# A change to a kernel

A Trainium2 kernel in raw Bass. Each change is traced through the code before it is run; then its result is given, and at the end why.

## The inputs

From the reference program:

~~~python
kernel_name = 'mk_flamingo_gated_d1_seqx_r4_f5d297'
~~~

The reference program's inputs, by name, type and shape:

~~~text
x: float32 [4, 512, 512]
ctx_512: float32 [4, 512, 128]
g_xattn: float32 [1]
g_ffn: float32 [1]
L0_xattn_W: float32 [1, 256]
L0_xattn_b: float32 [1]
L0_ffn_w1: float32 [1408, 512]
L0_ffn_w2: float32 [1408, 512]
L0_ffn_w3: float32 [512, 1408]
~~~

## The kernel

This version passes the check below. Parts that the changes do not touch are left out, as marked.

~~~python
import math
from contextlib import ExitStack
import concourse.bass as bass
from concourse import mybir
ALU = mybir.AluOpType
ACT = mybir.ActivationFunctionType
F32 = mybir.dt.float32
F16 = mybir.dt.float16
AX_X = mybir.AxisListType.X
P = 128
BANK = 512
LN_EPS = 1e-5
# ... lines 13 to 17 left out
def flamingo_gated_ffn(nc, x, ctx_in, g_xattn, g_ffn, W, b, w1, w2, w3, out):
    B, N, D = x.shape
    DC = ctx_in.shape[2]
    H = w1.shape[0]
    T = B * N // P
    TB = N // P
    KD = D // P
    KH = H // P
# ... lines 26 to 33 left out
    w_t = [w1.rearrange("(t p) d -> p t d", p=P), w2.rearrange("(t p) d -> p t d", p=P),
# ... lines 35 to 47 left out
    SGROUPS = [(0, 1), (1, 2), (2, 4), (4, 8), (8, 12), (12, 16)]
    SGROUP = [n for n, (lo, hi) in enumerate(SGROUPS) for _ in range(lo, hi)]
# ... lines 50 to 55 left out
    PIECES = [[(0, 3), (3, 6), (6, 9), (9, 11)], [(0, 3), (3, 6), (6, 9), (9, 11)],
# ... lines 57 to 81 left out
    with es:
# ... lines 83 to 89 left out
        minus_half = sb("minus_half", [P, 4])
# ... lines 91 to 98 left out
        t04 = sb("t04", [P, 1])
# ... lines 100 to 111 left out
        raw = [raw_room[:, :].rearrange("p (t d) -> p t d", d=D), raw2[:, 0:KH * D].rearrange("p (t d) -> p t d", d=D),
# ... lines 113 to 135 left out
        ln1 = sb("ln1", [P, T, 2])
        ln1_r = sb("ln1_r", [P, T])
        slope = sb("slope", [P, T])
        th_sum = sb("th_sum", [P, T])
        th_neg = sb("th_neg", [P, T])
        slope_mean = sb("slope_mean", [P, T])
# ... lines 142 to 147 left out
        ln1_ve = sb("ln1_ve", [P, T])
# ... lines 149 to 172 left out
        X_FLOOR = QUANT_EPS * math.sqrt(RMS_EPS * LN_EPS)
        H_FLOOR = QUANT_EPS * math.sqrt(RMS_EPS)
        X_SQUARE = math.sqrt((1.0 + RMS_EPS) / D)
        X_EPS = math.sqrt(RMS_EPS * LN_EPS) / X_SQUARE
# ... lines 177 to 186 left out
        w_in = [[sem(f"w_in{w}_{i}") for i in range(4)] for w in range(3)]
# ... lines 188 to 191 left out
        t_ready = sem("t_ready")
# ... lines 193 to 221 left out
        stats1 = sem("stats1")
        slopes = sem("slopes")
# ... lines 224 to 266 left out
        def _(sp):
            def load_x(i):
                sp.dma_start(c_all[:, i, 0:D], x_t[i]).then_inc(x_in[i], 16)
            def load_w(w, k):
                lo, hi = PIECES[w][k]
                sp.dma_start(raw[w][:, lo:hi, :], w_t[w][:, lo:hi, :]).then_inc(w_in[w][k], 16)
            def load_ctx(n):
                if n == B - 1:
                    sp.wait_ge(w_q_pool, count(CONV_POOL, 2, 0))
                sp.dma_start(ctx_sb[n], ctx_t[n]).then_inc(ctx_ld[n], 16)
# ... lines 277 to 282 left out
            def turn_w3(r):
                sp.wait_ge(w3_clip, r + 1)
                sp.dma_start_transpose(w3T[:, r, :, :], w3q[:, r, :]).then_inc(w3_in[r], 16)
            def turn_x(i):
                sp.wait_ge(xq_done, i + 1)
                if i >= XT:
                    sp.wait_ge(up_ps, i - XT + 1)
                sp.dma_start_transpose(xqT[:, i % XT, :, :], xq[:, i % XQ, :]).then_inc(xT_in[i % XQ], 16)
            def turn_h(t):
# ... lines 292 to 296 left out
                    sp.wait_ge(wT_ps, NG)
                if t == 2:
                    sp.wait_ge(s_summed, len(LATE))
                if t >= HT:
                    sp.wait_ge(y_ps, t - HT + 1)
                sp.dma_start_transpose(hqT[:, t % HT, :, :], hq[:, t % HQ, :]).then_inc(hT_in[t % HQ], 16)
            def store(t):
                sp.wait_ge(out_done[t % OUTS], t // OUTS + 1)
                sp.dma_start(out_t[t], out_ring[:, t % OUTS, :]).then_inc(out_st[t % OUTS], 16)
            def store_half(n):
                t = T - 1
                c = slice(n * HALF, (n + 1) * HALF)
                sp.wait_ge(out_done[t % OUTS], t // OUTS + 1 + n)
                sp.dma_start(out_t[t][:, c], out_ring[:, t % OUTS, c]).then_inc(out_st[t % OUTS], 16)
            load_ctx(0)
            load_x(0)
            load_w(0, 0)
            load_w(0, 1)
            load_w(0, 2)
            load_w(0, 3)
            load_x(1)
            load_ctx(1)
            load_w(1, 0)
            load_w(1, 1)
            load_w(1, 2)
            load_w(1, 3)
            load_x(2)
            load_x(3)
            load_w(2, 0)
            load_w(2, 1)
            load_w(2, 2)
            load_w(2, 3)
            load_x(4)
            load_x(5)
            load_w_wide()
            load_ctx(2)
            load_x(6)
            load_x(7)
            load_x(8)
# ... lines 336 to 394 stand in the diff
            store_half(0)
            store_half(1)
            for s in range(OUTS):
                sp.wait_ge(out_st[s], 16 * (len(range(s, T, OUTS)) + ((T - 1) % OUTS == s)))
        @block.gpsimd
        def _(pool):
            g = nc.gpsimd
            chain = [0]
            def link(ins):
                chain[0] += 1
                ins.then_inc(smalls_p, 1)
                pool.wait_ge(smalls_p, chain[0])
            g.memset(ones[:, :], 1.0).then_inc(consts, 1)
            link(g.memset(ident32[:, :], 0.0))
            g.affine_select(out=ident32[:, :], in_=ident32[:, :], compare_op=ALU.not_equal, fill=1.0,
                            base=0, pattern=[[-1, P]], channel_multiplier=1).then_inc(consts, 1)
            link(g.memset(ident16[:, :], 0.0))
            g.affine_select(out=ident16[:, :], in_=ident16[:, :], compare_op=ALU.not_equal, fill=1.0,
                            base=0, pattern=[[-1, P]], channel_multiplier=1).then_inc(consts, 1)
            g.memset(c_all[:, :, D:D + 1], X_FLOOR)
            g.memset(c_all[:, :, D + 1:D + 2], X_EPS).then_inc(consts, 1)
            link(g.memset(minus_half[:, :], -0.5))
            def hidden_floors():
# ... lines 418 to 433 stand in the diff
                pool.wait_ge(stats1, hi)
                pool.wait_ge(th_negs, n + 1)
                g.tensor_tensor(x1_mean[:, c], ln1[:, c, 0], th_neg[:, c], ALU.subtract).then_inc(x_means, 1)
            def affine_x(i):
                pool.wait_ge(icepts, UNIT[i] + 1)
                g.tensor_scalar(c_all[:, i, 0:D], c_all[:, i, 0:D], slope[:, i:i + 1], icept[:, i:i + 1], ALU.mult,
                                ALU.add).then_inc(affine_pool, 1)
            def step_x(u):
                lo, hi = UNITS[u]
                c = slice(lo, hi)
                pool.wait_ge(x_sq_done, hi)
                pool.wait_ge(x_topped, u + 1)
                link(g.tensor_tensor(rnorm[:, c], x1_sq[:, c], minus_half[:, 0:hi - lo], ALU.pow))
                g.tensor_tensor(x_step[:, 0, c], x_top[:, c], rnorm[:, c], ALU.mult).then_inc(x_stepped, 1)
            def dequant_gate(u):
                lo, hi = UNITS[u]
                pool.wait_ge(w_factored, 1)
                pool.wait_ge(x_stepped, u + 1)
                g.tensor_scalar(deq[:, 0, lo:hi], x_step[:, 0, lo:hi], w_deq[:, 0, :], None, ALU.mult).then_inc(dequants, 1)
            def dequant_up(u):
                lo, hi = UNITS[u]
                pool.wait_ge(w_factored, 2)
                pool.wait_ge(x_stepped, u + 1)
                g.tensor_scalar(deq[:, 1, lo:hi], x_step[:, 0, lo:hi], w_deq[:, 1, :], None,
                                ALU.mult).then_inc(dequant_up_0, 1)
            def dequant_x(u):
                lo, hi = UNITS[u]
                pool.wait_ge(w_factored, 2)
                pool.wait_ge(x_stepped, u + 1)
                g.tensor_tensor(deq[:, :, lo:hi], x_step[:, :, lo:hi].broadcast_to([P, 2, hi - lo]),
                                w_deq[:, :, :].broadcast_to([P, 2, hi - lo]), ALU.mult).then_inc(dequants, 1)
            def quant_x(i):
# ... lines 466 to 472 left out
            def add_mean(i):
                pool.wait_ge(xq_done, i + 1)
                pool.wait_ge(x_sq_done, i + 1)
                pool.wait_ge(x_topped, UNIT[i] + 1)
                pool.wait_ge(x_means, MGROUP[i] + 1)
                g.tensor_scalar(c_all[:, i, 0:D], c_all[:, i, 0:D], x1_mean[:, i:i + 1], 1.0, ALU.add,
                                ALU.mult).then_inc(x1_done, 1)
            def conv_rows(u):
                lo, hi = ROWS[u]
                pool.wait_ge(w_scaled, 1)
                g.tensor_scalar(w1q[:, lo - RAW:hi - RAW, :], raw[0][:, lo:hi, :], w_scale[:, 0:1], 1.0, ALU.mult,
                                ALU.mult).then_inc(w1_q, 1)
            def conv_w(w, n):
                pool.wait_ge(w_scaled, w + 1)
                if w < 2:
                    lo, hi = GROUPS[n]
                    g.tensor_scalar(w2q[:, lo:hi, :], raw[w][:, lo:hi, :], w_scale[:, w:w + 1], 1.0, ALU.mult,
                                    ALU.mult).then_inc(w_q_pool, 1)
                else:
                    g.tensor_scalar(w3q[:, n, :], raw[2][:, n, :], w_scale[:, 2:3], 1.0, ALU.mult,
                                    ALU.mult).then_inc(w_q_pool, 1)
            def ctx_product(n):
# ... lines 495 to 503 left out
            def quant_h(t):
# ... lines 505 to 508 left out
                    pool.wait_ge(hT_in[t % HQ], 16 * (t // HQ))
                g.tensor_scalar(hq[:, t % HQ, :], hid[:, t % HS, 0:H], h_scale[:, t:t + 1], QMAX * TINY, ALU.mult,
                                ALU.mult).then_inc(hq_done, 1)
            def dequant_h(n):
                lo, hi = HGROUPS[n]
                c = slice(lo, hi)
                pool.wait_ge(h_sq_done, hi)
                pool.wait_ge(h_topped, hi)
                if n == 0:
                    pool.wait_ge(w_factored, 3)
                link(g.tensor_tensor(h_r[:, c], h_sq[:, c], minus_half[:, 0:hi - lo], ALU.pow))
                link(g.tensor_tensor(h_step[:, c], h_top[:, c], h_r[:, c], ALU.mult))
                g.tensor_scalar(h_deq[:, c], h_step[:, c], w3_deq[:, 0:1], None, ALU.mult).then_inc(h_deq_done, 1)
            def add_x(t):
# ... lines 523 to 628 stand in the diff
            def sum_w(w, k):
                piece, lo, hi = ABS_ACT[w][k]
                n = sum(len(a) for a in ABS_ACT[:w]) + k
                if n >= 2:
                    act.wait_ge(w_abs_act, n - 1)
                act.wait_ge(w_in[w][piece], 16)
                v = raw[w][:, lo:hi, :]
                j = junk[:, n % 2, 0:(hi - lo) * v.shape[2]].rearrange("p (t d) -> p t d", t=hi - lo)
                s.activation(j, v, ACT.Abs, accum_out=w_abs[:, w, k:k + 1]).then_inc(w_abs_act, 1)
            def evac_w(w, n):
                act.wait_ge(wT_ps, n + 1)
                dst, src = transposed_w(w, n)
                s.activation(dst, src, ACT.Sign).then_inc(wT_act, 1)
            def evac_rows(t):
                act.wait_ge(w_scaled, 1)
                act.wait_ge(rows_ps, t + 1)
                s.activation(w1T[:, :, t * P:(t + 1) * P], ps_rows[t % 6].rearrange("p (k c) -> p k c", k=KD), ACT.Copy,
                             scale=w_scale[:, 0:1]).then_inc(rows_act, 1)
            def conv_w(w, n):
                act.wait_ge(w_scaled, w + 1)
                lo, hi = GROUPS[n]
                s.activation(w2q[:, lo:hi, :], raw[w][:, lo:hi, :], ACT.Copy, scale=w_scale[:, w:w + 1]).then_inc(w_q_act, 1)
            def store_sj(n):
                act.wait_ge(scores_sb, n + 1)
                act.dma_start(sj_rows[n].rearrange("(p t) -> p t", p=P),
                              s_half[:, n, 1, :]).then_inc(sj_stored[n - PRODUCTS], 16)
            def ctx_out(n):
                act.wait_ge(ct_ps, n + 1)
                s.activation(ctxT[:, n % OUTS, :], ps_y[1], ACT.Copy).then_inc(ct_sb[n], 1)
            def th_neg_x(n):
                lo, hi = MGROUPS[n]
                if n == 0:
                    act.wait_ge(t_ready, 1)
                act.wait_ge(tanh_done, hi)
                s.activation(th_neg[:, lo:hi], th_sum[:, lo:hi], ACT.Identity, bias=t03_all[:, 0:1],
                             scale=t03_neg[:, 0:1]).then_inc(th_negs, 1)
            def affine_x(i):
                act.wait_ge(slopes, SGROUP[i] + 1)
                act.wait_ge(icepts, UNIT[i] + 1)
                s.activation(c_all[:, i, 0:D], c_all[:, i, 0:D], ACT.Identity, bias=icept[:, i:i + 1],
                             scale=slope[:, i:i + 1]).then_inc(affine_act, 1)
            def scores_out(n):
                act.wait_ge(sj_ps, n + 1)
                s.activation(sj_wide[:, n - len(DIRECT), :].rearrange("p (c k) -> p c k", k=TB),
                             ps_y[1].rearrange("p (k c) -> p c k", k=TB), ACT.Copy).then_inc(sj_sb, 1)
            def score(i):
# ... lines 675 to 690 left out
            def square_x(i):
# ... lines 692 to 698 left out
            def evac_x(i):
                act.wait_ge(xT_ps, i + 1)
                s.activation(xqT[:, i % XT, :, :], ps_x16[:, 0:D].rearrange("p (k c) -> p k c", k=KD),
                             ACT.Copy).then_inc(xT_sb, 1)
            def silu(t):
                act.wait_ge(dequants, UNIT[t] + 1)
                if t >= GATES:
                    act.wait_ge(h_done, t - GATES + 1)
                act.wait_ge(gate_ps, t + 1)
                s.activation(gate[:, t % GATES, :], ps_gate[:, 0:H], ACT.Silu,
                             scale=deq[:, 0, t:t + 1]).then_inc(silu_done, 1)
            def square_h(t):
# ... lines 711 to 716 left out
                    act.wait_ge(floors, 1)
                s.activation(junk[:, t % 2, 0:H + 2], hid[:, t % HS, 0:H + 2], ACT.Square, scale=H_SQUARE,
                             accum_out=h_sq[:, t:t + 1]).then_inc(h_sq_done, 1)
            def finish(t):
                act.wait_ge(h_deq_done, HGROUP[t] + 1)
                act.wait_ge(x_means, MGROUP[t] + 1)
                if t >= OUTS:
                    act.wait_ge(out_st[t % OUTS], 16 * (t // OUTS))
                elif t == 2:
                    act.wait_ge(s_summed, 1)
                act.wait_ge(y_ps, t + 1)
                s.activation(out_ring[:, t % OUTS, :], ps_y[t % 2], ACT.Identity, bias=x1_mean[:, t:t + 1],
                             scale=h_deq[:, t:t + 1]).then_inc(y_out, 1)
            for lo, src in [(0, W), (2 * DC, g_xattn.rearrange("(o a) -> o a", o=1)),
                            (2 * DC + 1, g_ffn.rearrange("(o a) -> o a", o=1)),
                            (2 * DC + 2, b.rearrange("(o a) -> o a", o=1))]:
                act.dma_start(row[0:1, lo:lo + src.shape[1]], src).then_inc(row_in, 16)
            act.wait_ge(consts, 1)
            s.activation(junk_x[:, 1, 0:1], ones[:, 0:1], ACT.Silu).then_inc(gates_th, 1)
            def gates():
                act.wait_ge(spread_sb, 1)
                act.wait_ge(gates_th, 1)
                s.activation(t_cols[:, :], g_cols, ACT.Tanh).then_inc(gates_th, 1)
            ctx_out(0)
# ... lines 741 to 856 stand in the diff
            chain = [0]
            def link(ins):
                chain[0] += 1
                ins.then_inc(smalls_v, 1)
                dve.wait_ge(smalls_v, chain[0])
            def spread_out():
                dve.wait_ge(spread_ps, 1)
                v.tensor_scalar(b_quarter[:, :], ps_y[0][:, 2:3], 0.25, None, ALU.mult)
                v.tensor_copy(spread[:, :], ps_y[0][:, 0:5]).then_inc(spread_sb, 1)
            def gate_factors():
                dve.wait_ge(gates_th, 2)
                v.tensor_scalar(t03[:, :], t_cols[:, 0:1], 0.3, None, ALU.mult)
                v.tensor_scalar(t03_neg[:, :], t_cols[:, 0:1], -0.3 / N, None, ALU.mult)
                v.tensor_scalar(t03_all[:, :], t_cols[:, 0:1], -0.3, None, ALU.mult)
                v.tensor_scalar(t04[:, :], t_cols[:, 0:1], 0.4, None, ALU.mult).then_inc(t_ready, 1)
            def ctx_out(n):
                dve.wait_ge(ct_ps, n + 1)
                v.tensor_copy(ctxT[:, n % OUTS, :], ps_y[1]).then_inc(ct_sb[n], 1)
            def half_scores(n):
# ... lines 876 to 878 left out
                v.tensor_scalar(s_half[:, n, :, :],
                                ps_y[0][:, at:at + 2 * TB].rearrange("p (t u) -> p u t", u=2), 0.5, b_quarter[:, 0:1],
                                ALU.mult, ALU.add).then_inc(scores_sb, 1)
            def sum_scores(n):
                dve.wait_ge(ctx_times_w, n - PRODUCTS + 1)
                v.tensor_reduce(out=s_sums[:, n, :, :], in_=ctx_w[:, :, :, :], axis=AX_X, op=ALU.add).then_inc(s_summed, 1)
                dve.wait_ge(s_summed, n - PRODUCTS + 1)
                v.tensor_scalar(s_half[:, n, :, :], s_sums[:, n, :, :], 0.5, b_quarter[:, 0:1], ALU.mult, ALU.add).then_inc(scores_sb, 1)
            def stats_x(u):
                lo, hi = UNITS[u]
                for i in range(lo, hi):
                    dve.wait_ge(x_in[i], 16)
                    v.bn_stats(bn[:, i, :], c_all[:, i, 0:D]).then_inc(bn_done, 1)
# ... lines 892 to 897 stand in the diff
                    dve.wait_ge(t_ready, 1)
                dve.wait_ge(tanh_done, hi)
                dve.wait_ge(slopes, SGROUP[hi - 1] + 1)
                for i in range(lo, hi):
                    ins = v.tensor_scalar(icept[:, i:i + 1], th_sum[:, i:i + 1], t03_neg[:, 0:1], slope_mean[:, i:i + 1],
                                          ALU.mult, ALU.subtract)
                ins.then_inc(icepts, 1)
            def affine_x(i):
                dve.wait_ge(slopes, SGROUP[i] + 1)
                dve.wait_ge(icepts, UNIT[i] + 1)
                v.tensor_scalar(c_all[:, i, 0:D], c_all[:, i, 0:D], slope[:, i:i + 1], icept[:, i:i + 1], ALU.mult,
                                ALU.add).then_inc(affine_dve, 1)
            def make_x(u):
# ... lines 911 to 917 left out
                v.scalar_tensor_tensor(out=c_all[:, lo:hi, 0:D], in0=th_ring[:, lo % 4:lo % 4 + hi - lo, :],
                                       scalar=t03[:, 0:1], in1=c_all[:, lo:hi, 0:D], op0=ALU.mult,
                                       op1=ALU.add).then_inc(made, 1)
            def max_x(u):
# ... lines 922 to 929 left out
            def sum_w(w, k):
                piece, lo, hi = ABS_DVE[w][k]
                dve.wait_ge(w_in[w][piece], 16)
                rows = raw[w][:, lo:hi, :].rearrange("p t d -> p (t d)")
                at = len(ABS_ACT[w]) + k
                v.tensor_reduce(out=w_abs[:, w, at:at + 1], in_=rows, axis=AX_X, op=ALU.add,
                                apply_absolute_value=True).then_inc(w_abs_dve, 1)
            def scale_w(w):
                c = slice(w, w + 1)
# ... lines 939 to 942 left out
                link(v.tensor_scalar(w_step[:, c], w_tot[:, c], HUGE / WCOUNT, HUGE * QUANT_EPS, ALU.mult, ALU.max))
                v.reciprocal(w_scale[:, c], w_step[:, c]).then_inc(w_scaled, 1)
            def weight_factor(w):
                dve.wait_ge(w_scaled, w + 1)
                if w == 2:
                    v.tensor_scalar(w3_deq[:, 0:1], w_step[:, 2:3], t_cols[:, 1:2], W3_FACTOR, ALU.mult,
                                    ALU.mult).then_inc(w_factored, 1)
                else:
                    v.tensor_scalar(w_deq[:, w, :], w_step[:, w:w + 1], (HUGE if w == 0 else 1.0) / QMAX, None, ALU.mult).then_inc(w_factored, 1)
            def conv_w(w, n):
                dve.wait_ge(w_scaled, w + 1)
                if w < 2:
                    lo, hi = GROUPS[n]
                    dst, src = w2q[:, lo:hi, :], raw[w][:, lo:hi, :]
                else:
                    dst, src = w3q[:, n, :], raw[2][:, n, :]
                v.tensor_scalar(dst, src, w_scale[:, w:w + 1], TINY, ALU.mult, ALU.min).then_inc(w_q_dve, 1)
            def evac_w(w, n):
                dve.wait_ge(wT_ps, n + 1)
                dst, src = transposed_w(w, n)
                v.tensor_scalar(dst, src, -TINY, HUGE, ALU.max, ALU.mult).then_inc(wT_dve, 1)
            def evac_rows(u):
# ... lines 965 to 973 left out
            def clip_w1(c):
# ... lines 975 to 981 left out
            def clip_w3(r):
                if r in CONV_DVE[2]:
                    dve.wait_ge(w_q_dve, count(CONV_DVE, 2, r))
                else:
                    dve.wait_ge(w_q_pool, count(CONV_POOL, 2, r))
                v.tensor_scalar(w3q[:, r, :], w3q[:, r, :], TINY, -TINY, ALU.min, ALU.max).then_inc(w3_clip, 1)
            def hidden(t):
# ... lines 989 to 999 left out
            def max_h(t):
# ... lines 1001 to 1007 left out
            def add_x(t):
                dve.wait_ge(y_out, t + 1)
                o = out_ring[:, t % OUTS, :]
                v.tensor_tensor(o, o, c_all[:, t, 0:D], ALU.add).then_inc(out_done[t % OUTS], 1)
# ... lines 1012 to 1016 left out
                                ALU.mult).then_inc(hq_last, 1)
            def finish(t):
                dve.wait_ge(out_st[t % OUTS], 16 * (t // OUTS))
                dve.wait_ge(h_deq_done, HGROUP[t] + 1)
                dve.wait_ge(x1_done, t - BY_DVE + 1)
                dve.wait_ge(y_ps, t + 1)
                v.scalar_tensor_tensor(out=out_ring[:, t % OUTS, :], in0=ps_y[t % 2], scalar=h_deq[:, t:t + 1],
                                       in1=c_all[:, t, 0:D], op0=ALU.mult, op1=ALU.add).then_inc(out_done[t % OUTS], 1)
            def finish_half(n):
                t = T - 1
                c = slice(n * HALF, (n + 1) * HALF)
                dve.wait_ge(out_st[t % OUTS], 16 * (t // OUTS))
                dve.wait_ge(h_deq_done, HGROUP[t] + 1)
                dve.wait_ge(x1_done, t - BY_DVE + 1)
# ... lines 1031 to 1138 stand in the diff
            add_x(11)
            quant_last()
            add_x(12)
            add_x(13)
            finish(14)
            finish_half(0)
            finish_half(1)
        @block.tensor
        def _(pe):
            m = nc.tensor
            def spread_row():
                pe.wait_ge(row_in, 64)
                m.matmul(ps_y[0][:, 0:3], ones[0:1, :], row[0:1, 2 * DC:2 * DC + 3], start=True, stop=True)
                m.matmul(ps_y[0][:, 3:4], row[0:1, 0:DC], ones[0:1, 0:1], start=True, stop=True)
                m.matmul(ps_y[0][:, 4:5], row[0:1, DC:2 * DC], ones[0:1, 0:1], start=True, stop=True).then_inc(spread_ps, 1)
            def spare_left(by, n):
                pe.wait_ge({"spread": spread_sb, "scores": scores_sb, "sums": w_summed, "x": xT_sb}[by], n)
            def turn_ctx(n):
# ... lines 1157 to 1162 left out
            def scores(n, by, last_n):
# ... lines 1164 to 1176 left out
            def turn_x(i, by, last_n):
                pe.wait_ge(xq_done, i + 1)
                spare_left(by, last_n)
                for k in range(KD):
                    last = m.transpose(ps_x16[:, k * P:(k + 1) * P], xq[:, i % XQ, k * P:(k + 1) * P], ident16[:, :])
                last.then_inc(xT_ps, 1)
            def sum_w(w, by, last_n):
# ... lines 1184 to 1199 left out
            def turn_rows(u):
                lo, hi = ROWS[u]
                if u < RAW:
                    for piece, (first, end) in enumerate(PIECES[0]):
                        if first <= u < end:
                            pe.wait_ge(w_in[0][piece], 16)
# ... lines 1206 to 1209 left out
                for k in range(KD):
                    for t in range(lo, hi):
                        if u < RAW:
                            last = m.transpose(ps_rows[u % 6][:, k * P:(k + 1) * P], raw[0][:, t, k * P:(k + 1) * P],
# ... lines 1214 to 1254 left out
            def gate_product(t):
                if t >= 1:
                    pe.wait_ge(silu_done, t)
                product(t, 0, ps_gate, gate_ps)
# ... lines 1259 to 1264 left out
            def last_product(t):
# ... lines 1266 to 1278 left out
                    for n in range(2):
                        for k in range(KH):
                            last = m.matmul(ps_last[n], hqT[:, t % HT, k, :],
                                            w3T[:, n * KD // 2:(n + 1) * KD // 2, k, :], start=(k == 0), stop=(k == KH - 1))
                        last.then_inc(y_ps, 1)
                    return
                for k in range(KH):
                    last = m.matmul(ps_y[t % 2], hqT[:, t % HT, k, :], w3T[:, :, k, :], start=(k == 0), stop=(k == KH - 1))
                last.then_inc(y_ps, 1)
            pe.wait_ge(consts, 3)
            turn_ctx(0)
            spread_row()
            scores(0, "spread", 1)
            spread_scores(0)
# ... lines 1293 to 1311 stand in the diff
            turn_w(1, 4)
            turn_w(1, 5)
            gate_product(0)
            turn_x(1, "sums", 2)
            up_product(0)
            gate_product(1)
            sum_w(2, "x", 2)
            up_product(1)
            gate_product(2)
            up_product(2)
            gate_product(3)
            up_product(3)
            gate_product(4)
            up_product(4)
            gate_product(5)
            up_product(5)
            gate_product(6)
            up_product(6)
            last_product(0)
# ... lines 1331 to 1360 stand in the diff
            last_product(13)
            last_product(14)
            last_product(15)
_INS = ['x', 'ctx_512', 'g_xattn', 'g_ffn', 'L0_xattn_W', 'L0_xattn_b', 'L0_ffn_w1', 'L0_ffn_w2', 'L0_ffn_w3']
_OUTS = [((4, 512, 512), 'float32')]
def kernel(**inputs):
    import numpy as _np
    import concourse.bacc as _bacc
    from concourse import mybir as _mybir
    from concourse.bass_utils import run_bass_kernel_spmd as _run
    nc = _bacc.Bacc("TRN2", target_bir_lowering=False, num_devices=1)
    arrays, args = {}, []
    for name in _INS:
        a = _np.ascontiguousarray(inputs[name])
# ... lines 1375 to 1382 left out
~~~

## The check

Each version is built for the chip and then run in the instruction-level simulator with its race detector on. The run must end, and the outputs must be finite and agree with the reference within bounds. A version can fail by a data race, a semaphore race, a deadlock, NaN or inf, wrong values, a read of memory that it has not written, or a refusal by the build. The simulator fills memory that was never written with NaN and refuses most reads of bytes that still belong to an earlier tile. The race detector takes semaphore waits and drains, with what follows from them, as order. Queue order serves between TensorE's matmuls and transposes, except in the row-tile case below; on another engine it does not order a compute instruction's write after an earlier compute instruction's read, whatever the distance. It also counts as data races, when nothing orders them, two engines on one PSUM bank and 32-partition quadrant, reads included; two matmuls from different row tiles of one tiling mode into one bank and quadrant; and two Pool instructions in which different Q7 cores both read or both write the same 16 partitions, the cores being counted from each operand's start partition. A wait on an engine's compute instruction covers its earlier compute instructions. Most reads of SBUF or PSUM bytes last written under another tensor's name are refused, padding included.

## Change 1, to the kernel above

~~~diff
--- before.py
+++ after.py
@@ -336,59 +336,59 @@
             load_x(9)
             load_x(10)
             load_x(11)
+            load_x(12)
             turn_x(2)
             turn_x(3)
+            load_x(13)
+            load_x(14)
+            turn_w3(0)
             turn_x(4)
-            turn_w3(0)
-            load_x(12)
-            load_x(13)
             turn_x(5)
-            load_x(14)
+            turn_w3(1)
             load_x(15)
+            load_ctx(3)
+            turn_h(0)
             spread_sj(2)
-            turn_h(0)
             turn_x(6)
-            turn_w3(1)
-            load_ctx(3)
+            turn_h(1)
             turn_w3(2)
             turn_w3(3)
-            turn_h(1)
             turn_x(7)
             turn_h(2)
+            turn_h(3)
+            turn_x(8)
             spread_sj(3)
-            turn_x(8)
-            turn_h(3)
+            store(0)
             turn_h(4)
+            turn_x(9)
             turn_h(5)
-            turn_x(9)
-            store(0)
             turn_x(10)
+            store(1)
+            turn_h(6)
             turn_x(11)
-            turn_h(6)
-            store(1)
             store(2)
-            turn_x(12)
             turn_h(7)
             store(3)
+            turn_x(12)
             turn_h(8)
+            turn_x(13)
+            store(4)
+            turn_x(14)
+            store(5)
             turn_h(9)
-            store(4)
-            store(5)
-            turn_x(13)
-            turn_x(14)
+            turn_h(10)
+            turn_h(11)
             turn_x(15)
+            turn_h(12)
             store(6)
-            turn_h(10)
             store(7)
-            turn_h(11)
-            turn_h(12)
-            turn_h(13)
             store(8)
             store(9)
+            turn_h(13)
+            store(10)
             turn_h(14)
-            store(10)
+            store(11)
             turn_h(15)
-            store(11)
             store(12)
             store(13)
             store(14)
@@ -418,16 +418,6 @@
                 pool.wait_ge(wT_ps, NG)
                 g.memset(hid[:, :, H:H + 1], H_FLOOR)
                 g.memset(hid[:, :, H + 1:H + 2], H_EPS).then_inc(floors, 1)
-            def slopes_x(n):
-                lo, hi = SGROUPS[n]
-                c = slice(lo, hi)
-                pool.wait_ge(stats1, hi)
-                link(g.tensor_scalar(ln1_ve[:, c], ln1[:, c, 1], LN_EPS, None, ALU.add))
-                link(g.tensor_tensor(ln1_r[:, c], ln1_ve[:, c], minus_half[:, 0:hi - lo], ALU.pow))
-                if n == 0:
-                    pool.wait_ge(t_ready, 1)
-                link(g.tensor_scalar(slope[:, c], ln1_r[:, c], t04[:, 0:1], 1.0, ALU.mult, ALU.add))
-                g.tensor_tensor(slope_mean[:, c], slope[:, c], ln1[:, c, 0], ALU.mult).then_inc(slopes, 1)
             def mean_x(n):
                 lo, hi = MGROUPS[n]
                 c = slice(lo, hi)
@@ -523,106 +513,100 @@
                 pool.wait_ge(y_out, t + 1)
                 o = out_ring[:, t % OUTS, :]
                 g.tensor_tensor(o, o, c_all[:, t, 0:D], ALU.add).then_inc(out_done[t % OUTS], 1)
-            slopes_x(0)
             affine_x(0)
-            slopes_x(1)
             quant_x(0)
             affine_x(1)
             conv_rows(7)
             step_x(0)
+            dequant_gate(0)
             conv_rows(8)
-            slopes_x(2)
             conv_w(1, 2)
             conv_w(1, 3)
             conv_w(1, 4)
             affine_x(2)
             affine_x(3)
             quant_x(1)
-            dequant_gate(0)
+            hidden_floors()
+            dequant_up(0)
             step_x(1)
-            dequant_up(0)
+            ctx_product(2)
             dequant_x(1)
-            ctx_product(2)
-            hidden_floors()
             quant_x(2)
-            slopes_x(3)
+            quant_x(3)
             step_x(2)
-            quant_x(3)
             conv_w(2, 0)
+            dequant_x(2)
             conv_w(2, 1)
-            dequant_x(2)
             quant_x(4)
+            conv_w(2, 2)
+            mean_x(0)
             quant_x(5)
             step_x(3)
+            dequant_x(3)
             quant_h(0)
-            dequant_x(3)
-            conv_w(2, 2)
             quant_h(1)
             quant_x(6)
-            quant_x(7)
             conv_w(2, 3)
             dequant_h(0)
+            quant_x(7)
             step_x(4)
-            slopes_x(4)
+            dequant_x(4)
+            quant_h(2)
             ctx_product(3)
-            mean_x(0)
             affine_x(8)
-            dequant_x(4)
-            mean_x(1)
-            quant_h(2)
             affine_x(9)
-            dequant_h(1)
-            quant_x(8)
             quant_h(3)
             add_x(0)
+            quant_x(8)
             quant_h(4)
-            quant_h(5)
+            dequant_h(1)
             quant_x(9)
+            mean_x(1)
             step_x(5)
             dequant_x(5)
+            quant_h(5)
             dequant_h(2)
             add_x(1)
-            slopes_x(5)
             quant_x(10)
+            quant_h(6)
+            step_x(6)
+            dequant_x(6)
             add_x(2)
             quant_x(11)
-            step_x(6)
-            dequant_x(6)
-            quant_h(6)
+            affine_x(14)
+            quant_h(7)
+            mean_x(2)
+            add_x(4)
+            quant_x(12)
             dequant_h(3)
-            add_x(4)
-            quant_h(7)
-            quant_x(12)
+            quant_h(8)
+            affine_x(15)
+            quant_x(13)
+            dequant_h(4)
+            step_x(7)
             add_x(5)
-            affine_x(14)
-            quant_h(8)
+            dequant_x(7)
+            quant_x(14)
+            step_x(8)
             quant_h(9)
-            dequant_h(4)
-            affine_x(15)
+            quant_x(15)
+            quant_h(10)
+            quant_h(11)
+            dequant_x(8)
             add_x(6)
-            step_x(7)
-            quant_x(13)
-            quant_x(14)
-            mean_x(2)
-            quant_x(15)
+            quant_h(12)
+            dequant_h(5)
+            dequant_h(6)
+            mean_x(3)
+            quant_h(13)
             add_x(8)
-            dequant_x(7)
-            quant_h(10)
-            mean_x(3)
             add_x(9)
-            step_x(8)
-            dequant_h(5)
-            dequant_x(8)
-            quant_h(11)
-            dequant_h(6)
-            quant_h(12)
+            add_x(10)
+            quant_h(14)
+            dequant_h(7)
             add_mean(14)
-            quant_h(13)
-            dequant_h(7)
-            quant_h(14)
-            add_x(10)
+            add_mean(15)
             dequant_h(8)
-            add_mean(15)
         @block.scalar
         def _(act):
             s = nc.scalar
@@ -741,116 +725,116 @@
             gates()
             sum_w(0, 0)
             score(0)
+            score(1)
+            score(2)
             sum_w(0, 1)
-            score(1)
             sum_w(0, 2)
+            score(3)
             sum_w(0, 3)
-            score(2)
-            square_x(0)
-            score(3)
+            ctx_out(1)
             evac_rows(0)
             evac_rows(4)
-            ctx_out(1)
+            square_x(0)
+            sum_w(1, 0)
+            sum_w(1, 1)
+            evac_x(0)
+            sum_w(1, 2)
+            square_x(1)
+            scores_out(1)
+            sum_w(2, 0)
+            th_neg_x(0)
+            conv_w(1, 1)
             evac_rows(5)
-            sum_w(1, 0)
-            evac_x(0)
-            sum_w(1, 1)
-            sum_w(1, 2)
-            scores_out(1)
-            conv_w(1, 1)
-            sum_w(2, 0)
-            sum_w(2, 1)
+            score(4)
             evac_w(1, 1)
             evac_w(1, 2)
             evac_w(1, 3)
             evac_w(1, 4)
-            square_x(1)
-            score(4)
+            sum_w(2, 1)
             silu(0)
             evac_x(1)
+            square_x(2)
             sum_w(2, 2)
-            square_x(2)
             square_x(3)
             score(5)
             silu(1)
             score(6)
+            score(7)
             affine_x(4)
-            score(7)
             affine_x(5)
-            store_sj(2)
             silu(2)
             affine_x(6)
-            th_neg_x(0)
+            square_h(0)
+            affine_x(7)
+            silu(3)
+            store_sj(2)
             square_x(4)
             square_x(5)
-            affine_x(7)
-            silu(3)
-            square_h(0)
+            square_x(6)
             silu(4)
-            square_x(6)
             square_h(1)
+            square_h(2)
+            silu(5)
+            square_x(7)
+            square_h(3)
+            square_h(4)
+            silu(6)
             score(8)
-            square_x(7)
-            silu(5)
-            square_h(2)
-            th_neg_x(1)
             score(9)
-            square_h(3)
-            silu(6)
-            finish(0)
-            store_sj(3)
-            square_x(8)
-            square_h(4)
             score(10)
             score(11)
+            finish(0)
+            square_h(5)
+            square_x(8)
+            finish(1)
+            store_sj(3)
+            affine_x(10)
+            th_neg_x(1)
+            affine_x(11)
+            square_x(9)
+            square_h(6)
+            th_neg_x(2)
             silu(7)
-            affine_x(10)
-            affine_x(11)
-            square_h(5)
-            square_x(9)
-            square_x(10)
-            finish(1)
-            th_neg_x(2)
-            square_x(11)
             score(12)
             score(13)
-            square_h(6)
-            finish(2)
             silu(8)
             score(14)
             square_h(7)
+            finish(2)
+            finish(3)
+            square_x(10)
             silu(9)
+            square_x(11)
+            score(15)
+            finish(4)
+            silu(10)
             square_h(8)
-            finish(3)
-            silu(10)
-            finish(4)
-            square_x(12)
-            score(15)
-            square_x(13)
             finish(5)
+            finish(6)
             square_h(9)
             silu(11)
-            square_h(10)
-            finish(6)
-            finish(7)
-            finish(8)
+            square_x(12)
+            square_x(13)
+            th_neg_x(3)
             silu(12)
             square_x(14)
+            square_h(10)
             square_x(15)
             square_h(11)
+            finish(7)
             silu(13)
-            finish(9)
-            th_neg_x(3)
+            silu(14)
+            finish(8)
             square_h(12)
             square_h(13)
-            silu(14)
+            square_h(14)
+            finish(9)
             finish(10)
             silu(15)
-            square_h(14)
-            square_h(15)
             finish(11)
             finish(12)
             finish(13)
+            square_h(15)
         @block.vector
         def _(dve):
             v = nc.vector
@@ -892,6 +876,13 @@
                 for i in range(lo, hi):
                     dve.wait_ge(bn_done, i + 1)
                     v.bn_aggr(ln1[:, i, :], bn[:, i, :]).then_inc(stats1, 1)
+            def slopes_x(n):
+                lo, hi = SGROUPS[n]
+                c = slice(lo, hi)
+                dve.wait_ge(stats1, hi)
+                link(v.tensor_scalar(ln1_r[:, c], ln1[:, c, 1], LN_EPS, -0.5, ALU.add, ALU.mult))
+                link(v.tensor_scalar(slope[:, c], ln1_r[:, c], t04[:, 0:1], 1.0, ALU.mult, ALU.add))
+                v.tensor_tensor(slope_mean[:, c], slope[:, c], ln1[:, c, 0], ALU.mult).then_inc(slopes, 1)
             def intercept(u):
                 lo, hi = UNITS[u]
                 if u == 0:
@@ -1031,108 +1022,114 @@
                 dve.wait_ge(y_ps, t + 1 + n)
                 v.scalar_tensor_tensor(out=out_ring[:, t % OUTS, c], in0=ps_last[n], scalar=h_deq[:, t:t + 1],
                                        in1=c_all[:, t, c], op0=ALU.mult, op1=ALU.add).then_inc(out_done[t % OUTS], 1)
+            stats_x(0)
+            slopes_x(0)
             spread_out()
             gate_factors()
-            stats_x(0)
             half_scores(0)
             sum_w(0, 0)
             intercept(0)
+            make_x(0)
             sum_w(0, 1)
-            make_x(0)
             sum_w(0, 2)
+            max_x(0)
             stats_x(1)
+            slopes_x(1)
             scale_w(0)
             evac_rows(1)
-            max_x(0)
+            evac_rows(2)
             intercept(1)
-            evac_rows(2)
             sum_w(1, 0)
+            evac_rows(3)
+            weight_factor(0)
             half_scores(1)
-            evac_rows(3)
+            make_x(1)
+            clip_w1(0)
+            max_x(1)
+            stats_x(2)
+            slopes_x(2)
+            scale_w(1)
+            conv_w(1, 0)
+            weight_factor(1)
+            conv_w(1, 5)
             evac_rows(6)
-            clip_w1(0)
+            evac_w(1, 0)
+            intercept(2)
+            evac_rows(7)
+            sum_w(2, 0)
             clip_w1(1)
-            make_x(1)
-            stats_x(2)
-            scale_w(1)
-            weight_factor(0)
-            evac_rows(7)
-            conv_w(1, 0)
-            intercept(2)
+            stats_x(3)
             evac_rows(8)
-            conv_w(1, 5)
-            evac_w(1, 0)
-            max_x(1)
-            weight_factor(1)
-            sum_w(2, 0)
-            stats_x(3)
             evac_w(1, 5)
             make_x(2)
             stats_x(4)
+            slopes_x(3)
             max_x(2)
             hidden(0)
-            sum_scores(2)
+            max_h(0)
             intercept(3)
             scale_w(2)
-            max_h(0)
             hidden(1)
+            intercept(4)
+            clip_w3(0)
             make_x(3)
-            intercept(4)
             max_x(3)
             hidden(2)
-            clip_w3(0)
+            sum_scores(2)
+            clip_w3(1)
             make_x(4)
+            hidden(3)
             max_h(1)
-            hidden(3)
             max_x(4)
-            clip_w3(1)
-            stats_x(5)
+            weight_factor(2)
             hidden(4)
             clip_w3(2)
+            clip_w3(3)
+            max_h(2)
+            hidden(5)
+            stats_x(5)
             stats_x(6)
-            weight_factor(2)
-            clip_w3(3)
-            hidden(5)
+            slopes_x(4)
+            hidden(6)
+            sum_scores(3)
             intercept(5)
-            max_h(2)
-            sum_scores(3)
             max_h(3)
             make_x(5)
+            intercept(6)
             max_x(5)
-            stats_x(7)
-            hidden(6)
-            intercept(6)
             max_h(4)
             make_x(6)
             max_h(5)
+            hidden(7)
+            stats_x(7)
             max_x(6)
-            hidden(7)
+            stats_x(8)
+            slopes_x(5)
+            hidden(8)
             max_h(6)
-            stats_x(8)
-            hidden(8)
             intercept(7)
             affine_x(12)
+            intercept(8)
+            affine_x(13)
+            hidden(9)
+            make_x(7)
+            add_x(3)
             max_h(7)
+            max_x(7)
             max_h(8)
-            hidden(9)
-            affine_x(13)
-            make_x(7)
+            max_h(9)
             hidden(10)
-            max_x(7)
-            max_h(9)
-            intercept(8)
+            make_x(8)
+            hidden(11)
+            max_x(8)
             max_h(10)
-            add_x(3)
-            make_x(8)
-            max_x(8)
-            hidden(11)
+            max_h(11)
             hidden(12)
-            max_h(11)
+            hidden(13)
             add_x(7)
-            hidden(13)
             max_h(12)
+            hidden(14)
             max_h(13)
-            hidden(14)
             max_h(14)
             hidden(15)
             max_h(15)
@@ -1293,19 +1290,19 @@
             turn_rows(0)
             turn_rows(1)
             turn_rows(2)
+            turn_rows(3)
             sum_w(0, "scores", 1)
-            turn_rows(3)
+            turn_ctx(1)
             turn_rows(4)
+            scores(1, "sums", 1)
+            turn_x(0, "scores", 2)
             turn_rows(5)
-            turn_ctx(1)
-            scores(1, "sums", 1)
-            turn_rows(6)
-            turn_x(0, "scores", 2)
-            turn_rows(7)
-            turn_rows(8)
             spread_scores(1)
             sum_w(1, "x", 1)
+            turn_rows(6)
+            turn_rows(7)
             turn_w(1, 0)
+            turn_rows(8)
             turn_w(1, 1)
             turn_w(1, 2)
             turn_w(1, 3)
@@ -1331,30 +1328,30 @@
             gate_product(7)
             last_product(1)
             last_product(2)
-            gate_product(8)
             up_product(7)
             last_product(3)
+            gate_product(8)
             up_product(8)
-            last_product(4)
             gate_product(9)
             up_product(9)
+            last_product(4)
+            last_product(5)
             gate_product(10)
+            last_product(6)
+            gate_product(11)
             up_product(10)
-            last_product(5)
-            gate_product(11)
-            last_product(6)
+            last_product(7)
             up_product(11)
             gate_product(12)
-            last_product(7)
             last_product(8)
             up_product(12)
-            last_product(9)
             gate_product(13)
             up_product(13)
-            last_product(10)
             gate_product(14)
             up_product(14)
+            last_product(9)
             gate_product(15)
+            last_product(10)
             up_product(15)
             last_product(11)
             last_product(12)
~~~

### Trace

1. Hunks in order.
- SP: loads, `turn_*`, `store` and `load_ctx(3)` reordered; c_all, xqT, hqT, out_ring and their semaphores.
- Pool: `slopes_x` removed from the definitions; it waited `stats1`, waited `t_ready` for n == 0, and incremented `slopes`.
- Pool calls: the six `slopes_x` calls dropped; quant, step, dequant, add and mean calls reordered.
- ACT calls reordered: score, square, silu, finish, affine, th_neg.
- DVE: new `slopes_x` writing ln1_r, slope and slope_mean, with `link` on `smalls_v` and an increment of `slopes`; its arithmetic changes.
- DVE calls: `stats_x(0)`, `slopes_x(0)` now precede `spread_out()` and `gate_factors()`; the rest reordered.
- PE calls: turn_rows, sum_w, turn_ctx, scores, products reordered over PSUM.

2. SP trips. `turn_w3(0)` waits `w3_clip` 1, from DVE `clip_w3(0)`. `load_ctx(3)` waits `w_q_pool` for a Pool conversion; its constant is in left-out lines, as is part of the body of `turn_h`. The stores remain in rising order per slot: slot `t % OUTS` still sees increasing t. No printed line closes a cycle here, and the left-out bodies prevent a full check.

3. Pool without `slopes_x`: do `affine_x(0)` and others still see slope? Pool `affine_x` waits only `icepts`, `UNIT[i] + 1`. DVE `intercept(u)` waits `slopes`, `SGROUP[hi - 1] + 1`, before its increment of `icepts`, so slope of that group is complete by then. The removed `ln1_ve` has no other printed reader. `minus_half` is still written under `link` before Pool's later reads in `step_x` and `dequant_h`. Closed.

4. Counts of `slopes`: there are six groups, SGROUPS (0,1) to (12,16), and DVE calls n = 0..5 in order, so the values reach 6. For n = 3, hi = 8, and `stats1` must reach 8; the DVE trips stats_x(2), (3), (4) precede it. That UNITS reach 8 by then is in left-out lines. The n = 0 call follows `stats_x(0)`, which supplies `stats1` 1. The producer stays ahead of `intercept(0)`. No printed fault in the counts.

5. New operands on DVE: ln1_r, slope and slope_mean are SBUF F32 under their declared names, `t04[:, 0:1]` is a [P, 1] pointer scalar, and the ALU operations are add, mult and mult, add. These are legal for the engine. The Trainium skill's VectorE page says its drain does not make same-engine read-after-write safe; `link` supplies `dve.wait_ge(smalls_v, chain[0])` after the ln1_r and slope writes. Both dependent reads are ordered.

6. Who writes t04 before the first read? The only printed writer is `gate_factors`: `v.tensor_scalar(t04[:, :], t_cols[:, 0:1], 0.4, None, ALU.mult).then_inc(t_ready, 1)`. The old Pool code had `if n == 0: pool.wait_ge(t_ready, 1)`. The new function has no such wait. The DVE call order is `stats_x(0)`, `slopes_x(0)`, `spread_out()`, `gate_factors()`.
Trip n = 0: c = 0:1, `stats1` >= 1, ln1_r[:, 0:1] written, then `v.tensor_scalar(slope[:, c], ln1_r[:, c], t04[:, 0:1], 1.0, ...)`. Its `link` makes DVE wait for completion before reaching `spread_out`. `gate_factors` needs `gates_th` 2, and ACT's `gates` needs `spread_sb` 1, issued by that later `spread_out`. Hence t04 cannot be written before this read on any schedule. It is allocated as `t04 = sb("t04", [P, 1])` and has never been filled.

7. Is step 6 instead a race or a hang? The read finishes under `link` before the write is issued, so write-after-read is ordered. No wait on `t_ready` precedes it, so nothing stops. It is an unwritten read.

8. Arithmetic of the new function. Before: `ALU.add` LN_EPS, then `ALU.pow` by minus_half, i.e. (v + eps)^-0.5. Now: `LN_EPS, -0.5, ALU.add, ALU.mult`, i.e. -0.5(v + eps). At v = 1 this gives about -0.5 where 1 is needed, so slope becomes 1 - 0.5·t04 rather than 1 + t04. For nonzero gates this is a finite error in every group, met only at the final comparison.

9. ACT, remaining DVE and PE orders: `th_neg_x(0)` precedes Pool `mean_x(0)`; `finish(0)` waits `x_means`. PE `turn_x(0, "scores", 2)` needs DVE `half_scores(1)`, after PE `scores(1)`; no cycle in printed lines. Several bodies are left out, so no more is claimed.

10. Ranking: step 6 is certain on every schedule and occurs among the first DVE instructions. The lost power of step 8 comes later. The forecast is a refused or flagged read of never-written t04, with NaN as the nearest alternative label.

Verdict before the run: it reads memory that it has not written, or goes out of bounds (chance of passing: 2 in 100).

### Result

The version read memory that it had not written, or went out of bounds.

~~~text
RuntimeError: Attempt to read data for sbuf tensor t04 (id: 16) accessed memory that's uninitialized
~~~

## Trying a fix

Step 6 found it: the message's unwritten sbuf tensor `t04` is the scalar operand read by `slopes_x(0)` before `gate_factors()`. A repair needs the later call, step 6's missing `t_ready` wait, and `ALU.pow` for the `ALU.mult` that step 8 found.

~~~diff
--- before.py
+++ after.py
@@ -881,5 +881,7 @@
                 c = slice(lo, hi)
                 dve.wait_ge(stats1, hi)
-                link(v.tensor_scalar(ln1_r[:, c], ln1[:, c, 1], LN_EPS, -0.5, ALU.add, ALU.mult))
+                link(v.tensor_scalar(ln1_r[:, c], ln1[:, c, 1], LN_EPS, -0.5, ALU.add, ALU.pow))
+                if n == 0:
+                    dve.wait_ge(t_ready, 1)
                 link(v.tensor_scalar(slope[:, c], ln1_r[:, c], t04[:, 0:1], 1.0, ALU.mult, ALU.add))
                 v.tensor_tensor(slope_mean[:, c], slope[:, c], ln1[:, c, 0], ALU.mult).then_inc(slopes, 1)
@@ -1024,7 +1026,7 @@
                                        in1=c_all[:, t, c], op0=ALU.mult, op1=ALU.add).then_inc(out_done[t % OUTS], 1)
             stats_x(0)
-            slopes_x(0)
             spread_out()
             gate_factors()
+            slopes_x(0)
             half_scores(0)
             sum_w(0, 0)
~~~

`gate_factors()` now issues the write of `t04` first, and the wait for `t_ready` 1 orders the read on the same engine. `intercept(0)` still follows `slopes_x(0)`, so the `slopes` counts hold. `ALU.pow` restores the inverse root for all six groups. The remaining risks are a build that refuses an immediate -0.5 exponent and a fault in the reordered queues behind left-out bodies; both seem smaller than the chance of passing. Chance of passing: 85 in 100.

The patched version was refused by the build.

~~~text
DOES NOT COMPILE: (TensorScalarPtr: I-942)Source Kernel "kernel:"File "kernel.py",line 883 [INTERNAL_ERROR] [NCC_IXCG864] ISA check failed
 6# 0x000056180678359B in bin/walrus_driver
[cut]
~~~

### A second try, on top of the first

The first fault, unwritten `t04`, is no longer reported, but the first patch fell short: the build stops earlier with an ISA check on `TensorScalarPtr`, kernel.py line 883. Counting from the hunk that starts at 876, line 883 is the `ln1_r` line of `slopes_x`, where that patch put `ALU.add, ALU.pow` on the Vector engine. The change's own `ALU.mult` built there, so the refusal is likely of `ALU.pow` on that engine; every printed `ALU.pow` of the passing kernel stands on Pool. The message is cut and gives no reason. A repair must supply the inverse root without a Vector power. Pool's former add and power pair does so, signalled through a new semaphore, while slope and slope_mean stay on DVE.

~~~diff
--- before.py
+++ after.py
@@ -222,4 +222,5 @@
         stats1 = sem("stats1")
         slopes = sem("slopes")
+        slope_roots = sem("slope_roots")
         tanh_done = sem("tanh_done")
         icepts = sem("icepts")
@@ -419,4 +420,10 @@
                 g.memset(hid[:, :, H:H + 1], H_FLOOR)
                 g.memset(hid[:, :, H + 1:H + 2], H_EPS).then_inc(floors, 1)
+            def root_x(n):
+                lo, hi = SGROUPS[n]
+                c = slice(lo, hi)
+                pool.wait_ge(stats1, hi)
+                link(g.tensor_scalar(ln1_ve[:, c], ln1[:, c, 1], LN_EPS, None, ALU.add))
+                g.tensor_tensor(ln1_r[:, c], ln1_ve[:, c], minus_half[:, 0:hi - lo], ALU.pow).then_inc(slope_roots, 1)
             def mean_x(n):
                 lo, hi = MGROUPS[n]
@@ -514,5 +521,7 @@
                 o = out_ring[:, t % OUTS, :]
                 g.tensor_tensor(o, o, c_all[:, t, 0:D], ALU.add).then_inc(out_done[t % OUTS], 1)
+            root_x(0)
             affine_x(0)
+            root_x(1)
             quant_x(0)
             affine_x(1)
@@ -521,4 +530,5 @@
             dequant_gate(0)
             conv_rows(8)
+            root_x(2)
             conv_w(1, 2)
             conv_w(1, 3)
@@ -527,4 +537,5 @@
             affine_x(3)
             quant_x(1)
+            root_x(3)
             hidden_floors()
             dequant_up(0)
@@ -553,4 +564,5 @@
             dequant_x(4)
             quant_h(2)
+            root_x(4)
             ctx_product(3)
             affine_x(8)
@@ -566,4 +578,5 @@
             dequant_x(5)
             quant_h(5)
+            root_x(5)
             dequant_h(2)
             add_x(1)
@@ -881,5 +894,5 @@
                 c = slice(lo, hi)
                 dve.wait_ge(stats1, hi)
-                link(v.tensor_scalar(ln1_r[:, c], ln1[:, c, 1], LN_EPS, -0.5, ALU.add, ALU.pow))
+                dve.wait_ge(slope_roots, n + 1)
                 if n == 0:
                     dve.wait_ge(t_ready, 1)
~~~

The refused operation is gone, and Pool uses the two instructions that already built in the passing kernel. Waits on `stats1` and `slope_roots` order each handover, and the `t_ready` wait stays. The new risk is a cycle: each `root_x(n)` stands before Pool work that needs later DVE calls and after the Pool work that the preceding DVE calls need. Left-out bodies could upset one placement, as could a limit on semaphores or a hidden race from the reordering. Chance of passing: 82 in 100.

The patched version passed the check.

The patched version passes, and neither the read of unwritten `t04` nor the refusal of the build remains. It was not run on a chip. The patch cures the fault but gives up part of the move: the add and the power stay on Pool, while slope and slope_mean stay on DVE. No run tested the `t_ready` wait or the power's return alone. The first try said that a repair needs that wait, but in its own patch the `link` after the `ln1_r` write already made DVE wait for an instruction issued after `gate_factors()`, and such a wait covers the earlier ones. In the last patch no `link` stands between `gate_factors()` and the first read of `t04`, so there the `t_ready` wait gives the order. The places of the `root_x` calls rested partly on left-out bodies.

## Why change 1 failed

A pointer scalar, like most operands, must have been written before the instruction that reads it. A wait on the writer's semaphore gives that order, but it can be met only if neither the writer nor anything that the writer waits for stands behind that wait in the same queue. The rule comes from the first message and the code. Before the change, Pool waited for `t_ready` while DVE was free to reach `gate_factors`.

Two more rules decide the repair. A product with -0.5 is not a power of -0.5. That is arithmetic, and no run shows it alone. An inverse root taken by `ALU.pow` also needs an engine for which the build accepts the power. The second run shows that the Vector `ALU.add, ALU.pow` form with immediates is refused, not that every Vector power is; the Pool form builds. That the power is the refused part is inferred: the message names only the line, and the change's own form of it, which differs only in that operation, built.

A chip would be harmed by the failing version: slope for tile 0 would be formed from whatever bytes lay in t04 (not run).

The trace in hindsight. Step 6 decided it, following `spread_sb`, `gates_th` and t04 to a read that no schedule can save; step 7 rightly excluded a race and a hang.

Step 8 found a second fault, the product in place of the power. The patched version has `ALU.pow` again, on Pool; the failure of the product alone is not run, since the first run stopped on t04. Step 5 checked the operations that the change had; the second run shows that the natural correction of step 8, a power in the same Vector instruction, meets a refusal.

Steps 2, 4 and 9 rested partly on left-out bodies. The patched version keeps the change's reordering, apart from the later `slopes_x(0)` and the added `root_x` calls, and passes, so the check finds no cycle or race in that order.

To carry over. When a function moves to another engine's queue, check that every wait it held moves too or is covered by an order that the new queue already gives, that each call stands after every instruction of the new queue on which its operands depend, directly or through another engine, and that the build accepts each of its operations on the new engine.
